# A change to a kernel

A Trainium2 kernel in raw Bass. Each change is traced through the code before it is run; then its result is given, and at the end why.

## The inputs

The reference program's inputs, by name, type and shape:

~~~text
x: float32 [32, 128, 128]
ctx_1024: float32 [32, 120, 128]
fside_BxSxS2_0: float32 [32, 128, 120]
mask_1x1xSxS2_bk0: bool [1, 1, 128, 120]
mask_BxS2_bf0: bool [32, 120]
g_xattn: float32 [2]
g_ffn: float32 [2]
L0_xattn_w_q: float32 [128, 128]
L0_xattn_w_k: float32 [128, 128]
L0_xattn_w_v: float32 [128, 128]
L0_xattn_w_o: float32 [128, 128]
L0_ffn_gate_w: float32 [64, 128]
L0_ffn_gate_b: float32 [64]
L0_ffn_w1: float32 [64, 88, 128]
L0_ffn_w2: float32 [64, 128, 88]
L0_ffn_w3: float32 [64, 88, 128]
L0_ffn_ws1: float32 [176, 128]
L0_ffn_ws2: float32 [128, 176]
L0_ffn_ws3: float32 [176, 128]
L1_xattn_in_proj_weight: float32 [384, 128]
L1_xattn_in_proj_bias: float32 [384]
L1_xattn_out_w: float32 [128, 128]
L1_xattn_out_b: float32 [128]
L1_xattn_head_scales: float32 [16]
L1_ffn_Wr: float32 [128, 8]
L1_ffn_W1: float32 [8, 128, 512]
L1_ffn_b1: float32 [8, 512]
L1_ffn_W2: float32 [8, 512, 128]
L1_ffn_b2: float32 [8, 128]
~~~

## The kernel

This version passes the check below. Parts that the changes do not touch are left out, as marked.

~~~python
from contextlib import ExitStack
import concourse.bass as bass
from concourse import mybir
F32 = mybir.dt.float32
BF16 = mybir.dt.bfloat16
U32 = mybir.dt.uint32
I32 = mybir.dt.int32
U8 = mybir.dt.uint8
ALU = mybir.AluOpType
ACT = mybir.ActivationFunctionType
AX = mybir.AxisListType
B, S, D = 32, 128, 128
KV = 120
H, DK = 16, 8
G = 4
N = B * S
E0, K0, CAP, I0 = 64, 6, 64, 88
SI = 2 * I0
E1, I1 = 8, 512
K1 = N * 2 // E1
EPS = 1e-5
# ... lines 22 to 27 stand in the diff
    def __init__(self, eng, sem, per_batch, b):
        self.eng, self.sem, self.per_batch, self.b, self.k = eng, sem, per_batch, b, 0
    def then(self, instruction, apart=False):
        self.k += 1
        instruction.then_inc(self.sem, 1)
        value = self.b * self.per_batch + self.k
        if apart:
            Apart.wait(self.eng, self.sem, value)
        else:
            self.eng.wait_ge(self.sem, value)
    def note(self, instruction):
        self.k += 1
        instruction.then_inc(self.sem, 1)
    def settle(self):
        self.eng.wait_ge(self.sem, self.b * self.per_batch + self.k)
    def end(self):
        assert self.k == self.per_batch, (self.k, self.per_batch)
class Apart:
    set_up = None
    @classmethod
    def wait(cls, eng, event, value):
        if not isinstance(value, int) or value > 0:
            if not isinstance(value, int):
                eng.lower_val(value)
            eng.wait_ge(cls.set_up, 1)
            eng.wait_ge(event, value)
# ... lines 54 to 68 stand in the diff
    return tile[:, bass.ds(b, 1), :].rearrange("p o d -> p (o d)")
def row(dram, b):
    if isinstance(b, int):
        return dram[b]
    return dram[bass.ds(b, 1)].rearrange("o p d -> (o p) d")
def at_col(tile, b):
    if isinstance(b, int):
        return tile[:, b:b + 1]
    return tile[:, bass.ds(b, 1)]
def setup_block(nc, t, d, sem, ps):
# ... lines 79 to 90 left out
    with nc.Block() as block:
        @block.sync
        def _(sp):
# ... lines 94 to 96 left out
            for tile, src in loads:
                sp.dma_start(tile[:], src).then_inc(loaded, 16)
# ... lines 99 to 172 left out
def attention_block(nc, L, t, d, sem_, ps):
    def sem(name):
        return sem_(f"{name}_{L}")
    ev = Named()
    ev.ctx_loaded = sem("ctx_loaded")
    ev.rows_stored = sem("rows_stored")
    ev.stats1 = sem("stats1")
    ev.rstd1 = sem("rstd1")
    ev.xn = sem("xn")
    ev.xT = sem("xT")
    ev.xTc = sem("xTc")
    ev.qkv = sem("qkv")
    ev.q_kept = sem("q_kept")
    ev.q_heads = sem("q_heads")
    ev.k_kept = sem("k_kept")
    ev.v_kept = sem("v_kept")
    ev.scores = sem("scores")
    ev.mins = sem("mins")
    ev.exped = sem("exped")
    ev.turned = sem("turned")
    ev.pt_dve = sem("pt_dve")
    ev.pt_act = sem("pt_act")
    ev.pv = sem("pv")
    ev.out = sem("out")
    ev.proj = sem("proj")
    ev.resid = sem("resid")
    ev.stats2 = sem("stats2")
    ev.rstd2 = sem("rstd2")
    ev.xn2 = sem("xn2")
    ev.xT2 = sem("xT2")
    ev.xT2c = sem("xT2c")
    ev.logits = sem("logits")
    ev.negmax = sem("negmax")
# ... lines 206 to 211 stand in the diff
    ev.p2 = sem("p2")
    if L == 0:
        ev.xkept = sem("xkept")
        ev.sel = sem("sel")
        ev.sel_kept = sem("sel_kept")
        ev.cleared = sem("choices_cleared")
    else:
        ev.bias_loaded = sem("bias_loaded")
        ev.bias_parts = sem("bias_parts")
        ev.p0 = sem("p0")
        ev.p3 = sem("p3")
        ev.y_loaded = sem("expert_rows_loaded")
        ev.ysum = sem("ysum")
# ... lines 225 to 237 stand in the diff
        if not isinstance(value, int) or value > 0:
            eng.wait_ge(event, value)
    def heads(bank):
        return bank[:, 0:G * KV].rearrange("p (j k) -> p j k", j=G)
# ... lines 242 to 306 stand in the diff
                        mm = nc.tensor.matmul(heads(SC[r])[:, j, :], t.Qm[rows, u, j, :], t.Kf[rows, u, :],
# ... lines 308 to 442 stand in the diff
            def rstd(b, u, k, stats, ready, stepsem):
                Apart.wait(pool, stats, b + 1)
                queries0 = L == 0 and k == 0
                c = Steps(pool, stepsem, 2 if queries0 else 1, b)
                c.then(nc.gpsimd.tensor_scalar(t.rs[:, k, u, :], t.mv[:, k, u, 1:2], EPS, None, ALU.add))
                power = nc.gpsimd.tensor_tensor(t.rstd[:, k, u, :], t.rs[:, k, u, :], t.minus_half[:], ALU.pow)
                if queries0:
                    c.then(power)
                    power = nc.gpsimd.tensor_tensor(t.rstd[:, k, u, :], t.rstd[:, k, u, :], t.rowany[:], ALU.mult)
                power.then_inc(ready, 1)
                c.end()
            def split_bias(m, u):
                Apart.wait(pool, ev.bias_loaded, 16 * (m + 1))
                Apart.wait(pool, ev.scores, G * (m - 1))
# ... lines 457 to 463 left out
                nc.gpsimd.tensor_tensor(t.bp[:, u, 2, :], t.fb2[:, 1, :], t.bp[:, u, 1, :],
                                        ALU.subtract).then_inc(ev.bias_parts, 1)
                c.end()
            def head_queries(n, w):
                pool.wait_ge(ev.q_kept, n + 1)
                used(pool, ev.scores, G * (n - 1))
                nc.gpsimd.tensor_tensor(t.Qm[:, w, :, :], t.qf[:, w, :].unsqueeze(1).broadcast_to([D, G, S]),
                                        t.qmask[:].unsqueeze(2).broadcast_to([D, G, S]),
                                        ALU.mult).then_inc(ev.q_heads, 1)
            def expert_sum(m, u):
                Apart.wait(pool, ev.y_loaded, 16 * (m + 1))
                Apart.wait(pool, ev.y_used, m - 1)
                c = Steps(pool, ev.p3, 2, m)
                half, third = t.yrows[:, u, 0:3 * D], t.yrows[:, u, 3 * D:6 * D]
                c.then(nc.gpsimd.tensor_tensor(half, half, third, ALU.add))
                c.then(nc.gpsimd.tensor_tensor(t.ysum[:, u, :], t.yrows[:, u, 0:D], t.yrows[:, u, D:2 * D], ALU.add))
                nc.gpsimd.tensor_tensor(t.ysum[:, u, :], t.ysum[:, u, :], t.yrows[:, u, 2 * D:3 * D],
                                        ALU.add).then_inc(ev.ysum, 1)
                c.end()
            def add_out_bias(n):
                Apart.wait(pool, ev.xn, n + 1)
                nc.gpsimd.tensor_tensor(at(t.X, n), at(t.X, n), t.outbg[:], ALU.add).then_inc(ev.outb, 1)
            def keep_choice(p, u):
# ... lines 487 to 506 stand in the diff
        @block.vector
        def _(dve):
            ve = nc.vector
            def stats(b, u, k, event, c):
                c.then(ve.bn_stats(t.st[:, k, :], at(t.X, b)), apart=True)
                ve.bn_aggr(t.mv[:, k, u, :], t.st[:, k, :]).then_inc(event, 1)
            def add_experts(m, u):
                Apart.wait(dve, ev.ysum, m + 1)
                ve.scalar_tensor_tensor(at(t.X, m), t.ysum[:, u, :], ffn_gate, at(t.X, m), ALU.mult,
                                        ALU.add).then_inc(ev.y_used, 1)
                Apart.wait(dve, ev.y_used, m + 1)
            def norm1(n, u, c):
                dve.wait_ge(ev.stats1, n + 1)
                dve.wait_ge(ev.rstd1, n + 1)
                used(dve, ev.xT, n - 1)
                ve.tensor_scalar(t.xn[:, u, :], at(t.X, n), t.mv[:, 0, u, 0:1], t.rstd[:, 0, u, :],
                                 ALU.subtract, ALU.mult).then_inc(ev.xn, 1)
            def head_min(i, r):
                dve.wait_ge(ev.scores, G * i + r + 1)
                ve.tensor_reduce(t.mx[:, G * r:G * r + G], heads(SC[r]), AX.X, ALU.min).then_inc(ev.mins, 1)
            def keep_turned(i, r):
# ... lines 528 to 536 stand in the diff
                c.then(ve.reciprocal(t.rsum[:], sum_ps))
                used(dve, ev.proj, p - 1)
                scaled = ve.tensor_tensor(t.oT[:, u, :], pv_ps, t.rsum[:], ALU.mult)
                if L == 1:
                    c.then(scaled)
                    scaled = ve.tensor_scalar(t.oT[:, u, :], t.oT[:, u, :], t.qkvb[:, 2:3], t.hs[:],
                                              ALU.add, ALU.mult)
                scaled.then_inc(ev.out, 1)
            def residual(p, u, c):
                dve.wait_ge(ev.proj, p + 1)
                if L == 1:
                    dve.wait_ge(ev.outb, p + 1)
                ve.scalar_tensor_tensor(at(t.X, p), o_ps, attn_gate, at(t.X, p), ALU.mult,
# ... lines 550 to 570 stand in the diff
                c.note(ve.tensor_scalar(t.above[:], t.biased[:], t.top8[:, K0 - 1:K0], 0.0, ALU.is_gt, ALU.add,
                                        accum_out=t.n_above[:]))
                c.then(ve.tensor_scalar(t.equal[:], t.biased[:], t.top8[:, K0 - 1:K0], None, ALU.is_equal))
                c.note(ve.tensor_tensor_scan(t.n_equal[:], t.equal[:], t.equal[:], 0.0, ALU.add, ALU.max))
                c.then(ve.tensor_scalar(t.wanted[:], t.n_above[:], -1.0, float(K0), ALU.mult, ALU.add))
                c.then(ve.scalar_tensor_tensor(t.equal[:], t.n_equal[:], t.wanted[:], t.equal[:], ALU.is_le, ALU.mult))
# ... lines 577 to 618 stand in the diff
def experts0_block(nc, t, d, sem, ps):
    T4 = 4
    NB = B // T4
    GE = 8
    NG = E0 // GE
    NK = E0 // 2
    assert NB == NG
# ... lines 626 to 640 left out
    CUM = ps[4:8]
    FIRST = ps[3][:, 0:E0 // 4]
    PICK = ps[5:8]
    Z, Y, TP = ps[4], (ps[5], ps[7]), ps[6]
# ... lines 645 to 660 left out
    with nc.Block() as block:
# ... lines 662 to 702 left out
        def _(pe):
            def running_counts(j):
                for q in range(4 * j, 4 * j + 4):
                    mm = nc.tensor.matmul(CUM[j][:, 128 * (q % 4):128 * (q % 4) + 128],
# ... lines 707 to 709 left out
            def picks(n):
# ... lines 711 to 715 left out
                for h in range(2):
                    q = (k + h) // 2
                    mm = nc.tensor.matmul(PICK[n % 3][:, 129 * h:129 * h + 129],
# ... lines 719 to 721 left out
            def hidden(b, c):
# ... lines 723 to 725 left out
                for k, bank in enumerate(pair(n)):
                    mm = nc.tensor.matmul(bank[0:I0, :], t.ws13T[:, (2 * k + c) * I0:(2 * k + c + 1) * I0], rhs,
                                          start=True, stop=True)
                mm.then_inc(s_h, 1)
            def project(b):
# ... lines 731 to 735 left out
                for k in range(T4):
                    for c in range(2):
                        mm = nc.tensor.matmul(Z[:, D * k:D * k + D], t.uT[:, c, S * k:S * k + S],
                                              t.ws2T[:, c, :], start=(c == 0), stop=(c == 1))
                mm.then_inc(s_z, 1)
            def places(g):
# ... lines 742 to 746 left out
                for k in range(4):
                    mm = nc.tensor.transpose(TP[:, 128 * k:128 * k + 128], t.xp[:, 4 * (g % 4) + k, 0:D], t.ident[:])
                mm.then_inc(r_T, 1)
            def expert_hidden(g):
# ... lines 751 to 754 left out
                for e in range(GE):
                    for k, bank in enumerate(pair(n)):
                        mm = nc.tensor.matmul(bank[0:I0, CAP * e:CAP * e + CAP],
# ... lines 758 to 760 left out
            def outputs(g):
# ... lines 762 to 765 left out
                for e in range(GE):
                    h = CAP * (e % 2)
                    mm = nc.tensor.matmul(Y[g % 2][h:h + CAP, D * (e // 2):D * (e // 2) + D],
# ... lines 769 to 910 left out
    turned, copied, vstep, summed, k_v, k_cnt, k_sum = (sem(f"choice_{x}") for x in (
        "scores_T", "scores_T_copied", "vector_step", "sums", "bit_step", "bit_counts", "bit_sums"))
# ... lines 913 to 999 left out
def experts1_block(nc, t, d, sem, ps):
    NT = K1 // 128
    C1 = I1 // 128
    ev = Named()
    ev.oh = sem("moe_oh")
    ev.counted = sem("moe_counted")
    ev.picked = sem("moe_picked")
    ev.listed = sem("moe_listed")
    ev.gathered = sem("moe_gathered")
    ev.turned = sem("moe_turned")
    ev.turned_copied = sem("moe_turned_copied")
    ev.hidden = sem("moe_hidden")
    ev.gelu = sem("moe_gelu")
    ev.out = sem("moe_out")
    ev.scaled = sem("moe_scaled")
    ev.added = sem("moe_added")
    ev.weights = sem("moe_weights")
    ev.v_range = sem("moe_v_range")
    ev.v_y = sem("moe_v_y")
    ev.gate_ready = sem("moe_gate_ready")
    ev.gather_list = sem("moe_gather_list")
    ev.add_list = sem("moe_add_list")
    HB, Y, TB = ps[0:4], ps[4:6], ps[6:8]
# ... lines 1023 to 1036 left out
    with nc.Block() as block:
        @block.sync
        def _(sp):
            def load(e, u):
                Apart.wait(sp, ev.weights, 64 * e)
                later(sp, ev.scaled, 2 * (e - 1))
                sp.dma_start(t.w1x[:, u, :], row(d.w1x, e)).then_inc(ev.weights, 16)
                sp.dma_start(t.w2x[:, u, :, :].rearrange("p c d -> p (c d)"), row(d.w2x, e)).then_inc(ev.weights, 16)
                b1 = d.b1x[e] if isinstance(e, int) else d.b1x[bass.ds(e, 1)].rearrange("o p c -> (o p) c")
                sp.dma_start(t.b1x[:, u, :], b1).then_inc(ev.weights, 16)
                b2 = d.b2x[e:e + 1, :] if isinstance(e, int) else d.b2x[bass.ds(e, 1), :]
                sp.dma_start(t.b2x[:, u, :], b2.rearrange("o d -> (o d)").partition_broadcast(128)
                             ).then_inc(ev.weights, 16)
# ... lines 1050 to 1113 left out
        def _(act):
# ... lines 1115 to 1120 left out
            def gelu(e, u, s):
                for c in range(C1):
                    act.wait_ge(ev.hidden, 8 * e + 4 * s + c + 1)
                    later(act, ev.out, 2 * e + s - 1)
                    nc.scalar.activation(t.ge[:, s, c, :], HB[c][:, :], ACT.Gelu,
                                         bias=t.b1x[:, u, c:c + 1]).then_inc(ev.gelu, 1)
# ... lines 1127 to 1166 left out
        def _(dve):
            ve = nc.vector
            def ranges(e, u):
                s = Steps(dve, ev.v_range, 1, e)
                later(dve, ev.picked, NT * e)
                col = (lambda x: x[:, e:e + 1]) if isinstance(e, int) else (lambda x: x[:, bass.ds(e, 1)])
# ... lines 1173 to 1175 left out
            def count(e, u, ks):
                for k in ks:
                    dve.wait_ge(ev.picked, NT * e + k + 1)
                    ve.tensor_scalar(t.junk2[:, k % 2, :], TB[k % 2][:, 0:128], t.rank[:, k:k + 1],
                                     TB[k % 2][:, 128:129], ALU.is_le, ALU.add,
                                     accum_out=t.tokf[:, u, k:k + 1]).then_inc(ev.counted, 1)
# ... lines 1182 to 1184 left out
            def gates(e, u):
                dve.wait_ge(ev.gathered, 16 * NT * (e + 1))
                col = slice(D + e, D + e + 1) if isinstance(e, int) else bass.ds(e + D, 1)
# ... lines 1188 to 1190 left out
            def scale(e, u, s):
# ... lines 1192 to 1219 left out
def flamingo_kernel(nc, **dram):
    d = Named()
    d.x = dram["x"]
    d.ctxT = dram["ctxT"]
    d.fside = dram["fside"]
    d.mask0 = dram["mask0"]
# ... lines 1226 to 1239 left out
    d.gateT = dram["gateT"]
    d.gb = dram["gb"]
    d.wrT = dram["wrT"]
# ... lines 1243 to 1251 left out
    d.rows0 = nc.dram_tensor("token_rows0", [B, S, PAY0], F32, kind="Internal").ap()
    d.rows0_flat = d.rows0.rearrange("b s w -> (b s) w")
    d.choices = nc.dram_tensor("choice_rows", [B, S, K0 * D], F32, kind="Internal").ap()
    d.choices_flat = d.choices.rearrange("b s (k d) -> (b s k) d", d=D)
    d.rows = nc.dram_tensor("token_rows", [B, S, PAY1], F32, kind="Internal").ap()
    d.rows_flat = d.rows.rearrange("b s w -> (b s) w")
    d.out_flat = d.out.rearrange("b s w -> (b s) w")
    with ExitStack() as ctx:
        def sem(name):
            return ctx.enter_context(nc.semaphore(name))
        t = Named()
        Apart.set_up = sem("set_up")
        def tile(where, name, shape, dt, partitions=128):
            return where.enter_context(nc.sbuf_tensor(name, [partitions] + shape, dt))
        t.X = tile(ctx, "X", [B, D], F32)
        t.gate = tile(ctx, "gate", [4], F32)
        t.graw = tile(ctx, "graw", [4], F32)
        t.ident = tile(ctx, "ident", [128], F32)
# ... lines 1270 to 1272 left out
        t.XT = tile(ctx, "XT", [B, D], F32)
# ... lines 1274 to 1278 left out
        t.earlier = tile(ctx, "earlier", [128], F32)
        ps = [ctx.enter_context(nc.psum_tensor(f"bank{k}", [128, 512], F32)) for k in range(8)]
        with ExitStack() as ex0:
            t.ws13T = tile(ex0, "ws13T", [4 * I0], F32)
            t.gateT = tile(ex0, "gateT", [E0], F32)
            t.wrT = tile(ex0, "wrT", [E1], F32)
# ... lines 1285 to 1297 left out
            t.mask0 = tile(ex0, "mask0", [KV], BF16)
            t.rowany = tile(ex0, "rowany", [1], F32)
            t.padfar = tile(ex0, "padfar", [B * KV], F32)
            t.zeros = tile(ex0, "zeros", [K0 * D], F32)
# ... lines 1302 to 1312 left out
            t.ctx = tile(ex0, "ctx", [2, KV], F32)
            t.fb = tile(ex0, "fb", [2, KV], F32)
            t.fb2 = tile(ex0, "fb2", [2, KV], F32)
            t.bp = tile(ex0, "bp", [2, 3, KV], BF16)
            t.Qm = tile(ex0, "Qm", [2, G, S], F32)
            t.Kf = tile(ex0, "Kf", [2, KV], F32)
            t.qmask4 = tile(ex0, "qmask4", [G, G], F32)
            t.qmask = tile(ex0, "qmask", [G], F32)
            t.qbs = tile(ex0, "qbs", [1], F32)
            t.qkb = tile(ex0, "qkb", [2], F32)
# ... lines 1323 to 1329 stand in the diff
            t.mv = tile(ex0, "mv", [2, 2, 2], F32)
            t.rs = tile(ex0, "rs", [2, 2, 1], F32)
            t.rstd = tile(ex0, "rstd", [2, 2, 1], F32)
# ... lines 1333 to 1339 stand in the diff
            t.ex = tile(ex0, "ex", [2, E0], F32)
            t.exsum = tile(ex0, "exsum", [2, 1], F32)
            t.exrec = tile(ex0, "exrec", [1], F32)
            t.biased = tile(ex0, "biased", [E0], F32)
            t.top8 = tile(ex0, "top8", [8], F32)
            t.above = tile(ex0, "above", [E0], F32)
            t.n_above = tile(ex0, "n_above", [1], F32)
# ... lines 1347 to 1349 left out
            t.sel = tile(ex0, "sel", [2, E0], F32)
            t.ysum = tile(ex0, "ysum", [2, D], F32)
# ... lines 1352 to 1356 left out
            with ExitStack() as exs:
# ... lines 1358 to 1367 left out
                setup_block(nc, t, d, sem, ps)
# ... lines 1369 to 1383 left out
                t.yrows = tile(exa, "yrows", [2, K0 * D], F32)
# ... lines 1385 to 1401 left out
            t.first = tile(ex1, "first", [2], F32)
            t.last = tile(ex1, "last", [2], F32)
# ... lines 1404 to 1424 left out
def laid_out(i):
# ... lines 1426 to 1429 left out
    qb, kb, vb = inb.reshape(3, D)
# ... lines 1431 to 1468 left out
~~~

## The check

Each version is built for the chip and then run in the instruction-level simulator with its race detector on. The run must end, and the outputs must be finite and agree with the reference within bounds. A version can fail by a data race, a semaphore race, a deadlock, NaN or inf, wrong values, a read of memory that it has not written, or a refusal by the build. The simulator fills memory that was never written with NaN and refuses most reads of bytes that still belong to an earlier tile.

## Change 1, to the kernel above

~~~diff
--- before.py
+++ after.py
@@ -22,6 +22,8 @@
 NEG = -1e9
 FAR = -1e30
 UNROLL = 4
+AHEAD, BEHIND = 4, 4
+LOOP_FROM, LOOP_TO = 8, 28
 PAY0 = D + 2 * E0
 PAY1 = D + E1
 class Steps:
@@ -54,15 +56,17 @@
 class Named:
     pass
 def pipelined(eng, step):
-    def batches(i):
-        return [b if 0 <= b < B else None for b in (i + 2, i + 1, i, i - 1, i - 2)]
-    for i in range(-2, 4):
-        step(*batches(i), i % 2)
-    with eng.Fori(4, B - 3 - UNROLL, UNROLL) as i:
+    for i in range(-AHEAD, LOOP_FROM):
+        step(i, i % UNROLL)
+    with eng.Fori(LOOP_FROM, LOOP_TO - UNROLL + 1, UNROLL) as i:
         for k in range(UNROLL):
-            step(i + (k + 2), i + (k + 1), i + k, i + (k - 1), i + (k - 2), k % 2)
-    for i in range(B - 4, B + 2):
-        step(*batches(i), i % 2)
+            step(i + k, k)
+    for i in range(LOOP_TO, B + BEHIND):
+        step(i, i % UNROLL)
+def on(i, offset):
+    if isinstance(i, int):
+        return i + offset if 0 <= i + offset < B else None
+    return i + offset
 def at(tile, b):
     if isinstance(b, int):
         return tile[:, b, :]
@@ -206,6 +210,7 @@
     ev.rexp = sem("rexp")
     ev.payload = sem("payload")
     ev.v0 = sem("v0")
+    ev.v1 = sem("v1")
     ev.v3 = sem("v3")
     ev.v4 = sem("v4")
     ev.p1 = sem("p1")
@@ -225,13 +230,12 @@
         ev.y_used = sem("y_used")
         ev.outb = sem("outb")
     wq, wk, wv, wo = t.wqT[L], t.wkT[L], t.wvT[L], t.woT[L]
-    M1, M2, PV, TB = ps[0], ps[1], ps[2], ps[3]
-    SC = ps[4:8]
-    xT_ps, q_ps, k_ps = M1[:, 0:S], M1[:, S:2 * S], M1[:, 2 * S:2 * S + KV]
-    v_ps = M1[0:KV, 2 * S + KV:2 * S + KV + D]
-    o_ps, xT2_ps, lg_ps = M2[:, 0:D], M2[:, 128:256], M2[:, 256:256 + (E0 if L == 0 else E1)]
-    pv_ps, sum_ps = PV[:, 0:S], PV[:, S:2 * S]
     sc_w = E0 if L == 0 else E1
+    M, PV, TB, SC = ps[0], ps[1], ps[2:4], ps[4:8]
+    xT_ps, xT2_ps = M[:, 0:S], M[:, S:2 * S]
+    q_ps, k_ps, v_ps = M[:, 0:S], M[:, S:S + KV], M[0:KV, S + KV:S + KV + D]
+    lg_ps = M[:, S + KV + D:S + KV + D + sc_w]
+    pv_ps, sum_ps, o_ps = PV[:, 0:S], PV[:, S:2 * S], PV[:, 2 * S:2 * S + D]
     attn_gate = t.gate[:, 2 * L:2 * L + 1]
     ffn_gate = t.gate[:, 1:2]
     def used(eng, event, value):
@@ -242,65 +246,72 @@
     with nc.Block() as block:
         @block.sync
         def _(sp):
-            def load(n, u):
-                Apart.wait(sp, ev.ctx_loaded, n * 16)
-                used(sp, ev.qkv, n - 1)
-                sp.dma_start(t.ctx[:, u, :], row(d.ctxT, n)).then_inc(ev.ctx_loaded, 16)
+            def load(b, u):
+                Apart.wait(sp, ev.ctx_loaded, b * 16)
+                used(sp, ev.qkv, b - 1)
+                sp.dma_start(t.ctx[:, u, :], row(d.ctxT, b)).then_inc(ev.ctx_loaded, 16)
+            def clear_choices(b):
+                sp.dma_start(row(d.choices, b), t.zeros[:]).then_inc(ev.cleared, 16)
+            def load_bias(b, u):
+                Apart.wait(sp, ev.bias_loaded, b * 16)
+                used(sp, ev.bias_parts, b - 1)
+                sp.dma_start(t.fb[:, u, :], row(d.fside, b)).then_inc(ev.bias_loaded, 16)
+            def load_choices(b, u):
+                Apart.wait(sp, ev.y_loaded, b * 16)
+                used(sp, ev.ysum, b - 1)
+                sp.dma_start(t.yrows[:, u, :], row(d.choices, b)).then_inc(ev.y_loaded, 16)
+            def store_rows(b, v):
+                Apart.wait(sp, ev.payload, b + 1)
                 if L == 0:
-                    sp.dma_start(row(d.choices, n), t.zeros[:]).then_inc(ev.cleared, 16)
-            def load_side(n, u):
-                used(sp, ev.bias_loaded, n * 16)
-                used(sp, ev.bias_parts, n - 1)
-                sp.dma_start(t.fb[:, u, :], row(d.fside, n)).then_inc(ev.bias_loaded, 16)
-                used(sp, ev.y_loaded, n * 16)
-                used(sp, ev.ysum, n - 1)
-                sp.dma_start(t.yrows[:, u, :], row(d.choices, n)).then_inc(ev.y_loaded, 16)
-            def store_rows(p, u):
-                Apart.wait(sp, ev.payload, p + 1)
-                if L == 0:
-                    used(sp, ev.rows_stored, 16 * p)
-                    sp.dma_start(row(d.rows0, p), t.payload[:, u, 0:PAY0]).then_inc(ev.rows_stored, 16)
+                    used(sp, ev.rows_stored, 16 * b)
+                    sp.dma_start(row(d.rows0, b), t.payload[:, v, 0:PAY0]).then_inc(ev.rows_stored, 16)
                 else:
-                    used(sp, ev.rows_stored, 32 * p)
-                    sp.dma_start(row(d.rows, p), t.payload[:, u, 0:PAY1]).then_inc(ev.rows_stored, 16)
-                    sp.dma_start(row(d.out, p), at(t.X, p)).then_inc(ev.rows_stored, 16)
-            def step(m, n, i, p, r, u):
-                first, last = isinstance(m, int) and m == 0, isinstance(m, int) and m + 1 == B
-                if L == 1 and first:
-                    load_side(0, 0)
-                if m is not None:
-                    load(m, u)
-                    if L == 1 and not last:
-                        load_side(m + 1, 1 - u)
-                if r is not None:
-                    store_rows(r, u)
+                    used(sp, ev.rows_stored, 32 * b)
+                    sp.dma_start(row(d.rows, b), t.payload[:, v, 0:PAY1]).then_inc(ev.rows_stored, 16)
+                    sp.dma_start(row(d.out, b), at(t.X, b)).then_inc(ev.rows_stored, 16)
+            def step(i, k):
+                if L == 1 and on(i, 4) is not None:
+                    load_choices(on(i, 4), k % 2)
+                if on(i, 3) is not None:
+                    load(on(i, 3), (k + 1) % 2)
+                    if L == 1:
+                        load_bias(on(i, 3), (k + 1) % 2)
+                if L == 0 and on(i, 0) is not None:
+                    clear_choices(on(i, 0))
+                if on(i, -4) is not None:
+                    store_rows(on(i, -4), k)
             pipelined(sp, step)
             sp.wait_ge(ev.rows_stored, (16 if L == 0 else 32) * B)
             if L == 0:
                 sp.wait_ge(ev.cleared, 16 * B)
         @block.tensor
         def _(pe):
-            def transpose_x(m, u):
-                pe.wait_ge(ev.xn, m + 1)
-                used(pe, ev.v_kept, m)
+            def transpose_x(b, u):
+                pe.wait_ge(ev.xn, b + 1)
                 nc.tensor.transpose(xT_ps, t.xn[:, u, :], t.ident[:]).then_inc(ev.xT, 1)
-            def project(n, w):
-                pe.wait_ge(ev.xTc, n + 1)
-                pe.wait_ge(ev.ctx_loaded, 16 * (n + 1))
-                nc.tensor.matmul(q_ps, wq[:], t.xnT[:, w, :], start=True, stop=True)
-                nc.tensor.matmul(k_ps, wk[:], t.ctx[:, w, :], start=True, stop=True)
-                nc.tensor.matmul(v_ps, t.ctx[:, w, :], wv[:], start=True, stop=True).then_inc(ev.qkv, 1)
-            def biases(n, w, r):
+            def transpose_x2(b, v):
+                pe.wait_ge(ev.xn2, b + 1)
+                nc.tensor.transpose(xT2_ps, t.payload[:, v, 0:D], t.ident[:]).then_inc(ev.xT2, 1)
+            def project(b, u):
+                pe.wait_ge(ev.xTc, b + 1)
+                pe.wait_ge(ev.ctx_loaded, 16 * (b + 1))
+                nc.tensor.matmul(q_ps, wq[:], t.xnT[:, u, :], start=True, stop=True)
+                nc.tensor.matmul(k_ps, wk[:], t.ctx[:, u, :], start=True, stop=True)
+                nc.tensor.matmul(v_ps, t.ctx[:, u, :], wv[:], start=True, stop=True).then_inc(ev.qkv, 1)
+            def logits(b, u):
+                router = t.gateT if L == 0 else t.wrT
+                nc.tensor.matmul(lg_ps, t.xT2[:, u, :], router[:], start=True, stop=True).then_inc(ev.logits, 1)
+            def biases(b, u, r):
                 if L == 1:
-                    pe.wait_ge(ev.bias_parts, n + 1)
-                used(pe, ev.exped, G * (n - 1) + r + 1)
-                parts = [t.mask0[:]] if L == 0 else [t.bp[:, w, k, :] for k in range(3)]
-                for k, part in enumerate(parts):
+                    pe.wait_ge(ev.bias_parts, b + 1)
+                used(pe, ev.exped, G * (b - 1) + r + 1)
+                parts = [t.mask0[:]] if L == 0 else [t.bp[:, u, x, :] for x in range(3)]
+                for x, part in enumerate(parts):
                     nc.tensor.matmul(heads(SC[r]), t.identb[:], part.unsqueeze(1).broadcast_to([S, G, KV]),
-                                     start=(k == 0), stop=False)
-            def scores(i, u):
-                Apart.wait(pe, ev.q_heads, i + 1)
-                Apart.wait(pe, ev.k_kept, i + 1)
+                                     start=(x == 0), stop=False)
+            def scores(b, u):
+                Apart.wait(pe, ev.q_heads, b + 1)
+                Apart.wait(pe, ev.k_kept, b + 1)
                 for j in range(G):
                     for r in range(G):
                         rows = slice(32 * r, 32 * r + 32)
@@ -308,135 +319,146 @@
                                               start=False, stop=(j == G - 1))
                         if j == G - 1:
                             mm.then_inc(ev.scores, 1)
-            def turn(i, r):
-                pe.wait_ge(ev.exped, G * i + r + 1)
-                used(pe, ev.pt_act if r % 2 == 0 else ev.pt_dve, 2 * i + (r + 1) // 2)
+            def turn(b, r):
+                pe.wait_ge(ev.exped, G * b + r + 1)
+                if r == 0:
+                    used(pe, ev.pt_dve, b)
+                else:
+                    used(pe, ev.pt_act, 3 * b + r - 1)
                 for j in range(G):
-                    mm = nc.tensor.transpose(TB[0:KV, S * j:S * j + S], t.P[:, r, j, :], t.ident[:])
+                    mm = nc.tensor.transpose(TB[r % 2][0:KV, S * j:S * j + S], t.P[:, r, j, :], t.ident[:])
                 mm.then_inc(ev.turned, 1)
-            def values(i, u, r):
-                pe.wait_ge(ev.pt_dve if r % 2 == 0 else ev.pt_act, 2 * i + r // 2 + 1)
+            def values(b, v, r):
+                if r == 2:
+                    pe.wait_ge(ev.pt_dve, b + 1)
+                else:
+                    pe.wait_ge(ev.pt_act, 3 * b + (1, 2, 0, 3)[r])
                 if r == 0:
-                    used(pe, ev.out, i)
-                    Apart.wait(pe, ev.v_kept, i + 1)
+                    used(pe, ev.resid, b)
+                    Apart.wait(pe, ev.v_kept, b + 1)
                 for out, col in ((pv_ps, None), (sum_ps, t.headcols)):
                     for j in range(G):
-                        w = t.Vb[0:KV, u, j, 32 * r:32 * r + 32] if col is None else col[0:KV, r, :]
+                        w = t.Vb[0:KV, v, j, 32 * r:32 * r + 32] if col is None else col[0:KV, r, :]
                         mm = nc.tensor.matmul(out[32 * j:32 * j + 32, :], w,
                                               t.PT[0:KV, r, S * j:S * j + S], start=(r == 0 and col is None),
                                               stop=(r == G - 1), skip_group_check=True)
                 mm.then_inc(ev.pv, 1)
-            def project_out(p, w):
-                pe.wait_ge(ev.out, p + 1)
-                used(pe, ev.rexp, p)
-                nc.tensor.matmul(o_ps, t.oT[:, w, :], wo[:], start=True, stop=True).then_inc(ev.proj, 1)
-            def transpose_x2(p, w):
-                pe.wait_ge(ev.xn2, p + 1)
-                nc.tensor.transpose(xT2_ps, t.payload[:, w, 0:D], t.ident[:]).then_inc(ev.xT2, 1)
-            def logits(p, w):
-                pe.wait_ge(ev.xkept if L == 0 else ev.xT2c, p + 1)
-                router = t.gateT if L == 0 else t.wrT
-                nc.tensor.matmul(lg_ps, t.xT2[:, w, :], router[:], start=True, stop=True).then_inc(ev.logits, 1)
-            def step(m, n, i, p, r, u):
-                w = 1 - u
-                if i is not None:
-                    biases(i, u, 3)
-                    scores(i, u)
-                if p is not None:
-                    values(p, w, 3)
-                if n is not None:
-                    project(n, w)
-                if i is not None:
-                    turn(i, 0)
-                if n is not None:
-                    biases(n, w, 0)
-                if i is not None:
-                    turn(i, 1)
-                if p is not None:
-                    project_out(p, w)
-                if n is not None:
-                    biases(n, w, 1)
-                if i is not None:
-                    turn(i, 2)
-                    values(i, u, 0)
-                if n is not None:
-                    biases(n, w, 2)
-                if p is not None:
-                    transpose_x2(p, w)
-                if m is not None:
-                    transpose_x(m, u)
-                if i is not None:
-                    values(i, u, 1)
-                    turn(i, 3)
-                if p is not None:
-                    logits(p, w)
-                if i is not None:
-                    values(i, u, 2)
+            def project_out(b, u):
+                pe.wait_ge(ev.out, b + 1)
+                nc.tensor.matmul(o_ps, t.oT[:, u, :], wo[:], start=True, stop=True).then_inc(ev.proj, 1)
+            def step(i, k):
+                u, w = k % 2, (k + 1) % 2
+                here, before, after = on(i, 0), on(i, -1), on(i, 1)
+                if here is not None:
+                    biases(here, u, 3)
+                    scores(here, u)
+                if on(i, 1) is not None:
+                    used(pe, ev.v_kept, on(i, 1) + 1)
+                if on(i, -4) is not None:
+                    pe.wait_ge(ev.rexp, on(i, -4) + 1)
+                if on(i, 2) is not None:
+                    transpose_x(on(i, 2), u)
+                if on(i, -3) is not None:
+                    transpose_x2(on(i, -3), (k + 1) % 4)
+                if before is not None:
+                    values(before, (k + 3) % 4, 2)
+                    values(before, (k + 3) % 4, 3)
+                if on(i, -3) is not None:
+                    pe.wait_ge(ev.xkept if L == 0 else ev.xT2c, on(i, -3) + 1)
+                if on(i, 2) is not None:
+                    project(on(i, 2), u)
+                if on(i, -3) is not None:
+                    logits(on(i, -3), w)
+                if here is not None:
+                    turn(here, 0)
+                if after is not None:
+                    biases(after, w, 0)
+                if here is not None:
+                    turn(here, 1)
+                if after is not None:
+                    biases(after, w, 1)
+                if before is not None:
+                    project_out(before, w)
+                if here is not None:
+                    turn(here, 2)
+                if after is not None:
+                    biases(after, w, 2)
+                if here is not None:
+                    values(here, k, 0)
+                    values(here, k, 1)
+                    turn(here, 3)
             pipelined(pe, step)
         @block.scalar
         def _(act):
-            def keep_projections(n, w):
-                act.wait_ge(ev.qkv, n + 1)
-                used(act, ev.scores, G * (n - 1))
-                used(act, ev.q_heads, n - 1)
+            def keep_projections(b, u, v):
+                act.wait_ge(ev.qkv, b + 1)
+                if on_logits(b) is not None:
+                    act.wait_ge(ev.negmax, on_logits(b) + 1)
+                used(act, ev.q_heads, b - 1)
+                used(act, ev.scores, G * (b - 1))
                 qb, kb = (0.0, 0.0) if L == 0 else (t.qbs[:], t.qkb[:, 1:2])
-                nc.scalar.activation(t.qf[:, w, :], q_ps, ACT.Identity, bias=qb,
+                nc.scalar.activation(t.qf[:, u, :], q_ps, ACT.Identity, bias=qb,
                                      scale=-DK ** -0.5).then_inc(ev.q_kept, 1)
-                nc.scalar.activation(t.Kf[:, w, :], k_ps, ACT.Identity, bias=kb).then_inc(ev.k_kept, 1)
-                used(act, ev.pv, G * (n - 1))
+                nc.scalar.activation(t.Kf[:, u, :], k_ps, ACT.Identity, bias=kb).then_inc(ev.k_kept, 1)
+                used(act, ev.pv, G * (b - 3))
                 nc.scalar.activation(
-                    t.Vb[0:KV, w, :, :].rearrange("p j (r x) -> p j r x", x=40)[:, :, :, 0:DK],
+                    t.Vb[0:KV, v, :, :].rearrange("p j (r x) -> p j r x", x=40)[:, :, :, 0:DK],
                     v_ps.rearrange("p (j r d) -> p j r d", j=G, r=G), ACT.Copy).then_inc(ev.v_kept, 1)
-            def exponentials(i, r):
-                act.wait_ge(ev.mins, G * i + r + 1)
-                used(act, ev.turned, G * (i - 1) + r + 1)
+            def on_logits(b):
+                return b - 5 if not isinstance(b, int) or b >= 5 else None
+            def exponentials(b, r):
+                act.wait_ge(ev.mins, G * b + r + 1)
+                used(act, ev.turned, G * (b - 1) + r + 1)
                 for j in range(G):
                     e = nc.scalar.activation(t.P[:, r, j, :], heads(SC[r])[:, j, :], ACT.Exp,
                                              bias=t.mx[:, G * r + j:G * r + j + 1], scale=-1.0)
                 e.then_inc(ev.exped, 1)
-            def keep_turned(i, r):
+            def keep_turned(b, r):
                 if L == 0:
-                    act.wait_ge(ev.turned, G * i + r + 1)
-                    used(act, ev.pv, G * (i - 1) + r + 1)
-                    nc.scalar.activation(t.PT[0:KV, r, :], TB[0:KV, :], ACT.Copy).then_inc(ev.pt_act, 1)
+                    act.wait_ge(ev.turned, G * b + r + 1)
+                    used(act, ev.pv, G * (b - 1) + r + 1)
+                    nc.scalar.activation(t.PT[0:KV, r, :], TB[r % 2][0:KV, :], ACT.Copy).then_inc(ev.pt_act, 1)
                 else:
-                    Apart.wait(act, ev.turned, G * i + r + 1)
-                    Apart.wait(act, ev.pv, G * (i - 1) + r + 1)
-                    nc.scalar.activation(t.PT[0:KV, r, :], TB[0:KV, :], ACT.Copy,
-                                         scale=at_col(t.kept, i)).then_inc(ev.pt_act, 1)
-            def copy_x2(p, w):
-                act.wait_ge(ev.xT2, p + 1)
-                used(act, ev.logits, p - 1)
-                nc.scalar.activation(t.xT2[:, w, :], xT2_ps, ACT.Copy).then_inc(ev.xT2c, 1)
+                    Apart.wait(act, ev.turned, G * b + r + 1)
+                    Apart.wait(act, ev.pv, G * (b - 1) + r + 1)
+                    nc.scalar.activation(t.PT[0:KV, r, :], TB[r % 2][0:KV, :], ACT.Copy,
+                                         scale=at_col(t.kept, b)).then_inc(ev.pt_act, 1)
+            def copy_x(b, u):
+                act.wait_ge(ev.xT, b + 1)
+                used(act, ev.qkv, b - 1)
+                nc.scalar.activation(t.xnT[:, u, :], xT_ps, ACT.Copy).then_inc(ev.xTc, 1)
+            def copy_x2(b, u):
+                used(act, ev.logits, b - 1)
+                nc.scalar.activation(t.xT2[:, u, :], xT2_ps, ACT.Copy).then_inc(ev.xT2c, 1)
                 if L == 0:
-                    nc.scalar.activation(at(t.XT, p), xT2_ps, ACT.Copy).then_inc(ev.xkept, 1)
-            def copy_x(m, u):
-                act.wait_ge(ev.xT, m + 1)
-                used(act, ev.qkv, m - 1)
-                nc.scalar.activation(t.xnT[:, u, :], xT_ps, ACT.Copy).then_inc(ev.xTc, 1)
-            def router_exp(p, w):
-                act.wait_ge(ev.negmax, p + 1)
-                nc.scalar.activation(t.ex[:, w, 0:sc_w], lg_ps, ACT.Exp, bias=t.negmax[:, w, :],
-                                     accum_out=t.exsum[:, w, :]).then_inc(ev.rexp, 1)
-            def step(m, n, i, p, r, u):
-                w = 1 - u
-                if i is not None:
-                    exponentials(i, 0)
-                    exponentials(i, 1)
-                if n is not None:
-                    keep_projections(n, w)
-                if i is not None:
-                    exponentials(i, 2)
-                    keep_turned(i, 1)
-                    exponentials(i, 3)
-                if p is not None:
-                    copy_x2(p, w)
-                if m is not None:
-                    copy_x(m, u)
-                if i is not None:
-                    keep_turned(i, 3)
-                if p is not None:
-                    router_exp(p, w)
+                    nc.scalar.activation(at(t.XT, b), xT2_ps, ACT.Copy).then_inc(ev.xkept, 1)
+            def router_exp(b, u):
+                act.wait_ge(ev.negmax, b + 1)
+                used(act, ev.payload, b - 1)
+                nc.scalar.activation(t.ex[:, u, 0:sc_w], lg_ps, ACT.Exp, bias=t.negmax[:, u, :],
+                                     accum_out=t.exsum[:, u, :]).then_inc(ev.rexp, 1)
+            def step(i, k):
+                u, w = k % 2, (k + 1) % 2
+                here = on(i, 0)
+                if on(i, -3) is not None:
+                    act.wait_ge(ev.xT2, on(i, -3) + 1)
+                if on(i, 2) is not None:
+                    copy_x(on(i, 2), u)
+                if on(i, -3) is not None:
+                    copy_x2(on(i, -3), w)
+                if here is not None:
+                    exponentials(here, 0)
+                    exponentials(here, 1)
+                    keep_turned(here, 0)
+                    exponentials(here, 2)
+                    keep_turned(here, 1)
+                    exponentials(here, 3)
+                if on(i, 2) is not None:
+                    keep_projections(on(i, 2), u, (k + 2) % 4)
+                if here is not None:
+                    keep_turned(here, 3)
+                if on(i, -3) is not None:
+                    router_exp(on(i, -3), w)
             pipelined(act, step)
         @block.gpsimd
         def _(pool):
@@ -487,20 +509,23 @@
                 pool.wait_ge(ev.sel, p + 1)
                 dst = t.selall[:, :, p:p + 1] if isinstance(p, int) else t.selall[:, :, bass.ds(p, 1)]
                 nc.gpsimd.tensor_copy(dst.rearrange("p e o -> p (e o)"), t.sel[:, u, :]).then_inc(ev.sel_kept, 1)
-            def step(m, n, i, p, r, u):
-                if L == 1 and m is not None:
-                    split_bias(m, u)
-                    expert_sum(m, u)
-                if n is not None:
-                    head_queries(n, 1 - u)
+            def step(i, k):
+                u, w = k % 2, (k + 1) % 2
+                if on(i, 1) is not None:
+                    head_queries(on(i, 1), w)
+                if L == 1 and on(i, 2) is not None:
+                    add_out_bias(on(i, 2))
+                if on(i, 3) is not None:
                     if L == 1:
-                        add_out_bias(n)
-                if p is not None:
-                    rstd(p, 1 - u, 1, ev.stats2, ev.rstd2, ev.p2)
-                if m is not None:
-                    rstd(m, u, 0, ev.stats1, ev.rstd1, ev.p1)
-                if L == 0 and r is not None:
-                    keep_choice(r, u)
+                        expert_sum(on(i, 3), w)
+                if L == 1 and on(i, 2) is not None:
+                    split_bias(on(i, 2), u)
+                if on(i, 3) is not None:
+                    rstd(on(i, 3), w, 0, ev.stats1, ev.rstd1, ev.p1)
+                if on(i, -1) is not None:
+                    rstd(on(i, -1), w, 1, ev.stats2, ev.rstd2, ev.p2)
+                if L == 0 and on(i, -4) is not None:
+                    keep_choice(on(i, -4), u)
             pipelined(pool, step)
             if L == 0:
                 nc.gpsimd.memset(t.xp[:], 0.0)
@@ -528,9 +553,9 @@
                 dve.wait_ge(ev.turned, G * i + r + 1)
                 used(dve, ev.pv, G * (i - 1) + r + 1)
                 if L == 0:
-                    ve.tensor_copy(t.PT[0:KV, r, :], TB[0:KV, :]).then_inc(ev.pt_dve, 1)
+                    ve.tensor_copy(t.PT[0:KV, r, :], TB[r % 2][0:KV, :]).then_inc(ev.pt_dve, 1)
                 else:
-                    ve.tensor_scalar(t.PT[0:KV, r, :], TB[0:KV, :], at_col(t.kept, i), None,
+                    ve.tensor_scalar(t.PT[0:KV, r, :], TB[r % 2][0:KV, :], at_col(t.kept, i), None,
                                      ALU.mult).then_inc(ev.pt_dve, 1)
             def normalise(p, u, c):
                 dve.wait_ge(ev.pv, G * (p + 1))
@@ -550,21 +575,20 @@
                                         ALU.add).then_inc(ev.resid, 1)
                 Apart.wait(dve, ev.resid, p + 1)
                 stats(p, u, 1, ev.stats2, c)
-            def norm2(p, u):
+            def norm2(p, u, v):
                 dve.wait_ge(ev.stats2, p + 1)
                 dve.wait_ge(ev.rstd2, p + 1)
-                used(dve, ev.xT2, p - 1)
-                used(dve, ev.rows_stored, (16 if L == 0 else 32) * (p - 1))
-                ve.tensor_scalar(t.payload[:, u, 0:D], at(t.X, p), t.mv[:, 1, u, 0:1], t.rstd[:, 1, u, :],
+                used(dve, ev.rows_stored, (16 if L == 0 else 32) * (p - 3))
+                ve.tensor_scalar(t.payload[:, v, 0:D], at(t.X, p), t.mv[:, 1, u, 0:1], t.rstd[:, 1, u, :],
                                  ALU.subtract, ALU.mult).then_inc(ev.xn2, 1)
             def router_max(p, u, c):
                 dve.wait_ge(ev.logits, p + 1)
                 c.then(ve.tensor_reduce(t.lmax[:], lg_ps, AX.X, ALU.max))
                 ve.tensor_scalar(t.negmax[:, u, :], t.lmax[:], -1.0, None, ALU.mult).then_inc(ev.negmax, 1)
-            def router0(p, u, c):
+            def router0(p, u, v, c):
                 dve.wait_ge(ev.rexp, p + 1)
                 c.then(ve.reciprocal(t.exrec[:], t.exsum[:, u, :]))
-                c.note(ve.tensor_scalar(t.payload[:, u, D:D + E0], t.ex[:, u, :], t.exrec[:], None, ALU.mult))
+                c.note(ve.tensor_scalar(t.payload[:, v, D:D + E0], t.ex[:, u, :], t.exrec[:], None, ALU.mult))
                 c.then(ve.scalar_tensor_tensor(t.biased[:], t.ex[:, u, :], t.exrec[:], t.gb[:], ALU.mult, ALU.add),
                        apart=True)
                 c.then(ve.max(t.top8[:], t.biased[:]))
@@ -577,42 +601,43 @@
                 used(dve, ev.sel_kept, p - 1)
                 ve.tensor_tensor(t.sel[:, u, :], t.above[:], t.equal[:], ALU.add).then_inc(ev.sel, 1)
                 dve.wait_ge(ev.sel, p + 1)
-                ve.tensor_tensor_scan(t.payload[:, u, D + E0:PAY0], t.sel[:, u, :], t.sel[:, u, :], 0.0, ALU.add,
+                ve.tensor_tensor_scan(t.payload[:, v, D + E0:PAY0], t.sel[:, u, :], t.sel[:, u, :], 0.0, ALU.add,
                                       ALU.max).then_inc(ev.payload, 1)
-            def router1(p, u, c):
+            def router1(p, u, v, c):
                 dve.wait_ge(ev.rexp, p + 1)
                 c.then(ve.reciprocal(t.exrec[:], t.exsum[:, u, :]))
-                c.then(ve.tensor_scalar(t.payload[:, u, D:PAY1], t.ex[:, u, 0:E1], t.exrec[:], None, ALU.mult))
+                c.then(ve.tensor_scalar(t.payload[:, v, D:PAY1], t.ex[:, u, 0:E1], t.exrec[:], None, ALU.mult))
                 dst = t.scores1[:, :, p:p + 1] if isinstance(p, int) else t.scores1[:, :, bass.ds(p, 1)]
-                ve.tensor_copy(dst.rearrange("p e o -> p (e o)"), t.payload[:, u, D:PAY1]).then_inc(ev.payload, 1)
-            def step(m, n, i, p, r, u):
-                w = 1 - u
-                s0 = None if m is None else Steps(dve, ev.v0, 1, m)
-                s3 = None if p is None else Steps(dve, ev.v3, 3 if L == 0 else 4, p)
-                s4 = None if r is None else Steps(dve, ev.v4, 9 if L == 0 else 2, r)
-                if i is not None:
-                    for g in range(G):
-                        head_min(i, g)
-                    keep_turned(i, 0)
-                if p is not None:
-                    normalise(p, w, s3)
-                if r is not None:
-                    (router0 if L == 0 else router1)(r, u, s4)
-                if p is not None:
-                    residual(p, w, s3)
-                if i is not None:
-                    keep_turned(i, 2)
-                if m is not None:
+                ve.tensor_copy(dst.rearrange("p e o -> p (e o)"), t.payload[:, v, D:PAY1]).then_inc(ev.payload, 1)
+            def step(i, k):
+                u, w = k % 2, (k + 1) % 2
+                here, before = on(i, 0), on(i, -1)
+                s0 = None if on(i, 3) is None else Steps(dve, ev.v0, 1, on(i, 3))
+                s1 = None if before is None else Steps(dve, ev.v1, 2 if L == 0 else 3, before)
+                s3 = None if on(i, -3) is None else Steps(dve, ev.v3, 1, on(i, -3))
+                s4 = None if on(i, -4) is None else Steps(dve, ev.v4, 9 if L == 0 else 2, on(i, -4))
+                if here is not None:
+                    for r in range(G):
+                        head_min(here, r)
+                if s3 is not None:
+                    router_max(on(i, -3), w, s3)
+                if before is not None:
+                    normalise(before, w, s1)
+                if s0 is not None:
                     if L == 1:
-                        add_experts(m, u)
-                    stats(m, u, 0, ev.stats1, s0)
-                if p is not None:
-                    norm2(p, w)
-                if m is not None:
-                    norm1(m, u, s0)
-                if p is not None:
-                    router_max(p, w, s3)
-                for c in (s0, s3, s4):
+                        add_experts(on(i, 3), w)
+                    stats(on(i, 3), w, 0, ev.stats1, s0)
+                if before is not None:
+                    residual(before, w, s1)
+                if here is not None:
+                    keep_turned(here, 2)
+                if on(i, -2) is not None:
+                    norm2(on(i, -2), u, (k + 2) % 4)
+                if s4 is not None:
+                    (router0 if L == 0 else router1)(on(i, -4), u, k, s4)
+                if s0 is not None:
+                    norm1(on(i, 3), w, s0)
+                for c in (s0, s1, s3, s4):
                     if c is not None:
                         c.end()
             pipelined(dve, step)
@@ -1323,7 +1348,7 @@
             t.qf = tile(ex0, "qf", [2, S], F32)
             t.kept = tile(ex0, "kept", [B], F32, KV)
             t.headcols = tile(ex0, "headcols", [G, 32], F32)
-            t.Vb = tile(ex0, "Vb", [2, G, 160], F32)
+            t.Vb = tile(ex0, "Vb", [4, G, 160], F32)
             t.xn = tile(ex0, "xn", [2, D], F32)
             t.xnT = tile(ex0, "xnT", [2, D], F32)
             t.st = tile(ex0, "st", [2, 6], F32)
@@ -1333,7 +1358,7 @@
             t.mx = tile(ex0, "mx", [H], F32)
             t.rsum = tile(ex0, "rsum", [S], F32)
             t.oT = tile(ex0, "oT", [2, S], F32)
-            t.payload = tile(ex0, "payload", [2, PAY0], F32)
+            t.payload = tile(ex0, "payload", [4, PAY0], F32)
             t.xT2 = tile(ex0, "xT2", [2, D], F32)
             t.lmax = tile(ex0, "lmax", [1], F32)
             t.negmax = tile(ex0, "negmax", [2, 1], F32)
~~~

### Trace

1. The diff, hunk by hunk.
- Constants AHEAD=BEHIND=4, loop 8 to 28.
- `pipelined` passes (i, k) with k = i % 4, and `on` maps offsets to batches.
- New semaphore v1.
- PSUM: bank 0 (M) holds xT, xT2, q, k, v and lg. Bank 1 (PV) holds pv, sum and o. TB is banks 2 and 3. SC is unchanged.
- SP: the loads are split. Choices are at +4, ctx and bias at +3, the clear at 0, the store at -4 with slot k.
- PE: reordered. turn uses TB[r%2], with new pt_act and pt_dve counts.
- ACT: copies r=0,1,3. New negmax and payload waits.
- Pool and DVE: reordered. DVE copies r=2 only.
- Vb and payload get 4 slots.

2. Loop coverage. The prologue is i=-4..7 and the epilogue is 28..35. Fori(8,25,4) gives 8,12,16,20,24, covering 8..27. This holds even if the end bound is inclusive. Offsets inside the loop span batches 4..31. The smallest waits are G*(b-3) at b=10, 16*(p-3) at p=6 and on_logits 10-5, all positive. Step counts: s1 is normalise 1 (2 for L=1) plus stats 1, giving 2/3. s3 is router_max, 1. These agree.

3. Layout of M: q 0:128, k 128:248, v 248:376, lg 376:440. All fit in 512. o_ps is 256:384 of PV. xT aliases q, and xT2 aliases k and the start of v.

4. Bank M in step i.
- The PE transposes wait for v_kept ≥ i+2 (keep_projections(i+1), ACT step i-1) and rexp ≥ i-3 (router_exp(i-4), the last ACT op of step i-1). The q and k copies precede the v copy on ACT's FIFO, but the wait names only v_kept.
- Are the q and k reads ordered? `scores(here)` waits q_heads/k_kept ≥ i+1 only, for batch i. For batch i+1 the order rests on the later ACT instruction's increment. The Trainium skill, PSUM page, calls the ScalarE queue strict FIFO. The v copy is the last of the three, so this closes.
- router_max(i-4) is before negmax, which is before rexp. That covers DVE.
- ACT waits xT2 ≥ i-2 before copy_x, so both transposes are finished. When i-3 < 0 there is no xT2 transpose.
- project(i+2) waits xkept/xT2c(i-3) and xTc(i+2). logits follows project on PE.
- keep_projections(i+2) waits negmax ≥ (i-3)+1, so both logits and the DVE read are done. router_exp comes after it on ACT.
- Tail, i=30: no project. logits(27) waits xkept 28. The transposes at i=29 wait v_kept 31, and at i=30 `on(i,1)`=31 waits 32. Bank M is closed.

5. TB and counts. ACT's pt_act order per batch is r=0,1,3, giving values 3b+1, 3b+2, 3b+3. values waits (1,2,·,3), which matches.
- turn(b,0) on TB0: the previous reader is DVE r=2 of b-1, and it waits pt_dve ≥ b. Correct.
- turn(b,1) on TB1 waits 3b, which is r=3 of b-1. Correct.
- turn(b,2) on TB0 waits 3b+1. turn(b,3) on TB1 waits 3b+2. Both correct.
- PT[r] overwrite waits pv ≥ G(b-1)+r+1. The pv order stays 0,1,2,3 per batch, since r=2,3 of i-1 come before r=0,1 of i.

6. Bank PV in step i.
- values(i-1,2/3), then normalise(i-1) waits pv ≥ 4i.
- project_out(i-1) waits out ≥ i. residual waits proj.
- values(i,0) waits resid ≥ i, which is residual(i-1). The bank is serial.
- The start=True of o_ps falls between complete groups, and values(i,0) restarts each quadrant with `start=(r == 0 and col is None)`. The sum columns then find clear bits and overwrite.

7. Deadlock within step i? DVE order is head_min(i), router_max(i-3), normalise(i-1), stats, residual(i-1), keep_turned(i,2), norm2, router, norm1(i+3).
- PE scores(i) needs q_heads(i), from Pool step i-1, after q_kept(i) in ACT step i-2.
- transpose_x(i+2) needs norm1(i+2), from DVE step i-1. transpose_x2(i-3) needs norm2 at step i-1 (offset -2). values(i-1,2/3) needs copies from step i-1.
- ACT copy_x comes first, then exponentials need mins. turn(i,1) needs exped 1. project_out needs normalise, which comes after router_max and so needs logits, issued earlier.
- turn(i,2) needs pt_act 3i+1 and exped 2. values(i,0) needs residual, which precedes keep_turned(i,2) and needs proj. turn(i,3) needs exped 3.
- L=1: residual(i-1) needs outb, done long before. add_experts(i+3) needs expert_sum(i+3) in Pool step i, after head_queries(i+1) (q_kept from step i-1, scores ≥ 4i) and add_out_bias(i+2) (xn from step i-1).
- Pool rstd(i+3) waits stats1 of DVE step i, and norm1 at the end of DVE step i waits for it. rstd(i-1,1) serves norm2 in step i+1.
- split_bias(i+2) waits scores ≥ G(i+1), which is scores(i). biases(i+1) needs bias_parts ≥ i+2, from step i-1.
- No cycle appears.

8. Slots.
- Batch b: xn slot (b-3+1)%2 = b%2. ctx, fb and ysum are likewise b%2. yrows is k%2 = b%2.
- Vb write is (k+2)%4 = b%4. Its reads use k and (k+3)%4. The overwrite waits pv ≥ 4(b-3), which covers b-4.
- payload: norm2 (k+2)%4 = (i-2)%4, transpose (k+1)%4 = (i-3)%4, router and store k = (i-4)%4. All consistent.
- norm2(p) waits rows_stored ≥ 16(p-3), the store of p-4, issued in SP step p. That store followed the payload and so the transpose. This replaces the dropped xT2 wait.

9. Two-slot buffers whose distance grew.
- mv[1]/rstd[1]: stats2(p) is written in DVE step p+1 and norm2(p) reads in step p+2. stats2(p+2) comes in step p+3, after semaphore waits on DVE. Pool rstd(p+2) waits stats2(p+2), which follows norm2(p) on DVE. Ordered.
- Kf slot u: keep_projections(i+2) waits scores ≥ 4(i+1). qf waits q_heads ≥ i+1. Qm(n) waits scores 4(n-1).
- negmax(p) overwrites p-2. logits(p) came after PE's wait rexp ≥ p, so it is ordered.
- ex/exsum: router_exp(b) waits payload ≥ b-1, which is router(b-2), in DVE step b+2. Ordered.
- mx: head_min(i,r) is ordered through biases waiting exped of i-1.
- X in L=1: add_out_bias(n) waits xn. The out store of X follows payload.

10. Semaphore ambiguity on SP.
- Each load waits for the previous full count before issuing, so one is in flight per semaphore.
- store_rows waits 16b (32b for L=1), with waits only at pair boundaries.
- cleared is waited only at 16·B.
- load(b) waits qkv ≥ b-1, from PE step b-4, and SP step b-3 follows. load_choices(b) waits ysum ≥ b-1, from Pool step b-5.
- clear_choices inside the loop follows `load`, whose ctx_loaded Apart.wait precedes it. At i=29..31 its row is static.
- Some waits changed form between Apart.wait and plain, next to register operands. The printed lines do not show what the builder requires there. Each DMA with a dynamic row is preceded by Apart waits, with one plain wait after them.

11. Space. Vb grows 2×640×4 = 5120 bytes and payload grows 2×256×4 = 2048 bytes. The total cannot be formed from the printed lines. One extra semaphore per layer is added. Register use in the loop grows with more offsets, and no limit for it is printed.

12. Weighing. No certain fault was found. The riskiest new access is bank M, shared by three engines. It is closed by the waits traced in step 4, among them the PE waits on v_kept, rexp and xkept/xT2c, ACT's early xT2 wait and the negmax wait in keep_projections. The remaining risks are unseen: registers or space at build, and a same-engine order the detector might not accept. The forecast is a pass.

Verdict before the run: it passes the check (chance of passing: 66 in 100).

### Result

The version passed the check. It also gave the right result on a Trainium2 chip.

## Why change 1 passed

A near version failed with a data race:

~~~text
PsumBankConflict: PSUM bank conflict (core 0): Activation READ(bank0) and the earlier PE WRITE(bank0) both use PSUM bank 0, partitions 0-31, and nothing orders them: the earlier instruction is PE instruction #233 and engine Activation is only synchronized with PE instructions through #232.
Prior Instruction I-777 :  PE Matmult wait:S[xn2_0]>=1 out=[dt.float32@bank0_set+128:[[512, 128], [1, 128]]] in=[dt.float32@ident_set:[[128, 128], [1, 128]], dt.float32@payload_set:[[1024, 128], [1, 128]]] start_tensor_calc=True stop_tensor_calc=True is_transpose=True tile_size=(128, 128) tile_position=(0, 0)  update:S[xT2_0]++1
[cut]
~~~

From that version to this one:

~~~diff
--- before.py
+++ after.py
@@ -300,5 +300,4 @@
                 nc.tensor.matmul(v_ps, t.ctx[:, u, :], wv[:], start=True, stop=True).then_inc(ev.qkv, 1)
             def logits(b, u):
-                pe.wait_ge(ev.xkept if L == 0 else ev.xT2c, b + 1)
                 router = t.gateT if L == 0 else t.wrT
                 nc.tensor.matmul(lg_ps, t.xT2[:, u, :], router[:], start=True, stop=True).then_inc(ev.logits, 1)
@@ -365,4 +364,6 @@
                     values(before, (k + 3) % 4, 2)
                     values(before, (k + 3) % 4, 3)
+                if on(i, -3) is not None:
+                    pe.wait_ge(ev.xkept if L == 0 else ev.xT2c, on(i, -3) + 1)
                 if on(i, 2) is not None:
                     project(on(i, 2), u)
@@ -428,5 +429,4 @@
                 nc.scalar.activation(t.xnT[:, u, :], xT_ps, ACT.Copy).then_inc(ev.xTc, 1)
             def copy_x2(b, u):
-                act.wait_ge(ev.xT2, b + 1)
                 used(act, ev.logits, b - 1)
                 nc.scalar.activation(t.xT2[:, u, :], xT2_ps, ACT.Copy).then_inc(ev.xT2c, 1)
@@ -441,4 +441,6 @@
                 u, w = k % 2, (k + 1) % 2
                 here = on(i, 0)
+                if on(i, -3) is not None:
+                    act.wait_ge(ev.xT2, on(i, -3) + 1)
                 if on(i, 2) is not None:
                     copy_x(on(i, 2), u)
~~~

The change puts `xT_ps` (columns 0:128) and `xT2_ps` (128:256) in one bank, M, which is bank 0. The deciding rule is in the Trainium skill, "PSUM — Partial Sum Buffer": two engines collide on one bank and 32-partition quadrant even at different columns. The message applies the same rule.

PE issues `transpose_x` and then `transpose_x2`. In the near version `copy_x` waited `act.wait_ge(ev.xT, b + 1)` and `used(act, ev.qkv, b - 1)`, neither of which covers `transpose_x2`, and the xT2 wait sat inside `copy_x2`, which comes later. The message names I-777 with `wait:S[xn2_0]>=1`, output at `bank0_set+128`: `transpose_x2` of batch 0, step i=3. ACT was synchronized through #232, one short of #233. The ACT read is cut off; it is likely `copy_x` of batch 5. Placing `act.wait_ge(ev.xT2, on(i, -3) + 1)` ahead of `copy_x` keeps both transposes finished before ACT touches the bank.

The other moved wait guards the next handover. `project` writes `k_ps` (128:248) over `xT2_ps`, and its own waits cover only `xTc` and `ctx_loaded`. With `pe.wait_ge(ev.xkept if L == 0 else ev.xT2c, on(i, -3) + 1)` left inside `logits`, that write was unordered against `copy_x2` (not run: the near version stopped earlier). This version also ran correctly on a chip.

The trace in hindsight. The forecast was right. Step 4 decided it: "ACT waits xT2 ≥ i-2 before copy_x" is the line whose absence failed the near version, and the step also caught the xkept/xT2c wait ahead of `project`.

Step 2 is false in "The smallest waits are G*(b-3) at b=10, 16*(p-3) at p=6 and on_logits 10-5": those give 28, 48 and 6, while `used(dve, ev.sel_kept, p - 1)` at p=4 gives 3. All remain positive, so the conclusion stands.

Step 10 left open what the builder needs around `Apart.wait`, and step 11 could form no space or register total from the printed lines. The successful build settles both, and the detector accepted the same-engine orders doubted in step 12.

To carry over. When a change merges several PSUM regions into one bank, check each reader's wait against every PE write that can reach that bank before or during the read, not only the write of its own columns. Check likewise that each PE write waits for the last reader of any region in the bank.
